# A change to a kernel

A Trainium2 kernel in raw Bass. Each change is traced through the code before it is run; then its result is given, and at the end why.

## The inputs

The reference program's inputs, by name, type and shape:

~~~text
L0_attn_x: float32 [4, 1024, 256]
L0_attn_W_theta: float32 [64, 256]
L0_attn_W_phi: float32 [64, 256]
L0_attn_W_g: float32 [256, 256]
L0_ffn_ln1_w: float32 [256]
L0_ffn_ln2_w: float32 [256]
L0_ffn_wqkv: float32 [384, 256]
L0_ffn_wo: float32 [256, 256]
L0_ffn_gate_w: float32 [8, 256]
L0_ffn_w13: float32 [8, 1024, 256]
L0_ffn_w2: float32 [8, 256, 512]
~~~

## The kernel

This version passes the check below. Parts that the changes do not touch are left out, as marked.

~~~python
from contextlib import ExitStack
import numpy as np
import concourse.bass as bass
from concourse import mybir
F32 = mybir.dt.float32
BF16 = mybir.dt.bfloat16
I32 = mybir.dt.int32
U32 = mybir.dt.uint32
ALU = mybir.AluOpType
ACT = mybir.ActivationFunctionType
AX = mybir.AxisListType
P = 128
NBATCH, SEQ, D = 4, 1024, 256
KD = D // P
TPB = SEQ // P
NTILE = NBATCH * TPB
LATENT = 64
NH, NKV, HD = 16, 4, 16
GRP = NH // NKV
QK = (NH + NKV) * HD
QKV = (NH + 2 * NKV) * HD
NE, TOPK, FFN = 8, 2, 512
KF = FFN // P
EPS = 1e-5
CH = 512
QR = SEQ // CH
TPR = CH // P
THETA = 10000.0
HK = NKV * HD // 2
KPARTS = (3, 2, 1)
STACK = sum(KPARTS) * HD
NMAX = 2
NPACK = 1 + GRP
MASKED = -1e38
NSTACK = 3
GROUPS = ((0,), (1,), (2,), (3,))
RW = D + 2
NOWHERE = 1 << 20
PAD_BLOCKS = 4
NBLK, NYOUT, NLABEL = 4, 3, 8
LAST = len(GROUPS) - 1
def split_rows():
    blocks, left = [], [0]
    for gi, g in enumerate(GROUPS):
        n = left[-1] + TOPK * len(g) * SEQ
        blocks.append((n + NE * (P - 1)) // P if gi == LAST else -(-(n - NE * (P - 1)) // P))
        left.append(n - blocks[-1] * P)
    return blocks, left[:-1]
NB, LEFT = split_rows()
NLEFT = max(LEFT) // P
assert all(n in (0, NLEFT * P) for n in LEFT)
MOST = 16
assert all(LEFT[gi] + len(g) * SEQ <= MOST * P for gi, g in enumerate(GROUPS))
WORK = [(gi, c) for gi in range(len(GROUPS)) for c in range(NB[gi])]
HEAD_GROUPS = [(b, g) for b in range(NBATCH) for g in range(NKV)]
def max_units(r):
    if r:
        return [(jj, hh, 1, CH, (jj + 1) * P) for jj in range(TPR) for hh in range(GRP)]
    units = []
    for jj in range(TPR):
        w = (jj + 1) * P
        nh = GRP if jj < 2 else 2
        units += [(jj, h0, nh, w if jj < 2 else CH, w) for h0 in range(0, GRP, nh)]
    return units
def max_banks(r, u):
    return 1 if not r and max_units(r)[u][0] == 0 else 2
def heads_in(r, kt):
    n = min(GRP, CH // (CH - max(kt * P - r * CH, 0)))
    return n, range(0, GRP, n)
KEYS = ((0, 1, 2, 3), (4, 0, 5, 1, 6, 2, 7, 3))
def all_scored(b, g, r, kt):
    return ("score", b, g, r, kt, heads_in(r, kt)[1][-1])
RSQRT_STEPS = 11
NORM1_STEPS, NORM2_STEPS, NORM3_STEPS = RSQRT_STEPS + 2, RSQRT_STEPS + 3, RSQRT_STEPS + 1
PROJECT_DUE = ((-900, -800), (-2, 24), (8, 36), (20, 48))
def route_steps(gi):
    return 14, 3 + 1 + 3 + 2 * (gi > 0) + 4 + (2 if gi == LAST else 13) + 6 + (0 if not gi else 8 if gi == LAST else 14), 3
def scatter_steps(gi):
    nt = len(GROUPS[gi]) * TPB
    return [("scatter", gi, 0, c) for c in range(nt)] + [("scatter", gi, TOPK, c) for c in range(NLEFT * (gi > 0))] + [
        ("scatter", gi, 1, c) for c in range(nt)]
LATENCY = 0.15
LANDING = {"load_x": 6.0, "x1_store": 5.0, "x1_load": 6.0, "split_store": 3.2, "stack": 3.5, "maxT": 2.0, "pack": 3.0, "recip_store": 3.5, "spread": 8.0, "base_store": 4.0,
           "fill": 6.0, "carry": 7.0, "w13": 8.0, "w2": 8.0, "scatter": 4.5, "fetch": 5.0, "down": 3.5}
WORK_OF = {
# ... lines 86 to 93 left out
    "norm3": (("DVE", 0.23),), "h2": (("ACT", 0.5),), "fold": (("ACT", 1.05),), "h2T": (("PE", 0.45), ("ACT", 0.65)),
    "gate": (("PE", 0.6), ("DVE", 0.22)), "route": (("DVE", 0.27),), "rank": (("PE", 0.3), ("DVE", 0.6)), "weight": (("DVE", 0.25),),
    "wexp": (("ACT", 0.3),), "scatter": (("POOL", 1.3),), "carry": (("SP", 0.6),), "ids": (("POOL", 0.5),), "fill": (("SP", 0.6),), "w13": (("SP", 0.6),), "w2": (("SP", 0.6),),
    "fetch": (("SP", 0.6),), "label": (("POOL", 0.25),), "blockT": (("PE", 0.25), ("DVE", 0.45)), "gatedT": (("PE", 0.45), ("ACT", 0.62)),
    "down": (("PE", 1.75), ("DVE", 0.5), ("POOL", 1.6))}
def work_of(step):
    stage, *at = step
    if stage == "gram":
        return (("PE", 3.45), ("ACT", 0.65)) if at[1] else (("PE", 3.45),)
    if stage == "split":
        b, c, u, i = at
        return ((("DVE", 0.73) if not b else ("POOL", 1.25), ("ACT", 0.68), ("POOL", 1.2), ("ACT", 0.68), ("DVE", 0.73) if not b else ("POOL", 1.2))[i],)
    if stage == "max":
        b, g, r, u = at
        jj, h0, nh, pitch, w = max_units(r)[u]
        columns = CH + w if r else nh * w
        return ("PE", columns / 2400 + 0.06 * nh), ("DVE", 0.18 + columns / 960)
    if stage in ("score", "pv"):
        b, g, r, kt = at[:4]
        w = CH - max(kt * P - r * CH, 0)
        if stage == "score":
            n = heads_in(r, kt)[0]
            return ("PE", n * w / 2400), ("ACT", 0.19 + n * w / 1200)
        last = kt == KEYS[r][-1]
        return (("PE", 0.17 + w / 600), ("ACT", 0.65)) if last else (("PE", 0.17 + w / 600),)
    if stage == "up":
        return (("PE", 1.75), ("DVE", 0.72)) if at[1] else (("PE", 1.75), ("ACT", 0.62), ("DVE", 0.72))
    return WORK_OF[stage]
ENGINES = ("PE", "DVE", "ACT", "POOL", "SP")
RING = 7
IN_RING = ("pair", "xnT", "gram", "square", "x1", "hT", "v", "k_mm", "q1_mm", "q2_mm", "max", "maxT", "score", "wo", "h2T", "gate", "rank",
           "blockT", "up", "gatedT", "down")
AHEAD = {"DVE": 1.7, "ACT": 1.9}
def plan():
    orders, steps, place = {e: [] for e in ENGINES}, [], {}
    done, count = {}, {}
    clock = dict.fromkeys(ENGINES, 0.0)
    pending = {e: {} for e in ENGINES}
# ... lines 132 to 134 left out
    NEVER = 1e9
    def chunk(b, g, r):
        return (b * NKV + g) * QR + r
    def chunk_at(m):
        return m // QR // NKV, m // QR % NKV, m % QR
    pvs = [("pv", b, g, r, kt) for b, g in HEAD_GROUPS for r in range(QR) for kt in KEYS[r]]
    pv_at = {step: m for m, step in enumerate(pvs)}
    def through(b, g):
        return [all_scored(b, g, QR - 1, last_kt[-1]), ("max", b, g, QR - 1, len(max_units(QR - 1)) - 1)]
    def needs(step):
        stage, *at = step
        b = at[0] if at else 0
        if stage == "load_x":
# ... lines 148 to 180 left out
        if stage in ("k_mm", "q1_mm", "q2_mm"):
# ... lines 182 to 252 left out
        if stage in ("rank", "wexp"):
            return [("route", b, route_steps(b)[0] - 1)]
# ... lines 255 to 276 left out
            return [scatter_steps(gi)[-1]] + [("blockT", b - NBLK), ("label", b - NBLK)] * (b >= NBLK)
        if stage == "label":
            return [("fetch", b)] + [("down", b - NLABEL)] * (b >= NLABEL)
        if stage == "blockT":
            return [("fetch", b)] + [("up", b - 2, 1)] * (b > 1)
        if stage == "up":
            return [("blockT", b), ("fold", KD - 1, NE - 1), ("route", WORK[b][0], sum(route_steps(WORK[b][0])) - 1)] + [("gatedT", b - 2)] * (b > 1)
        if stage == "gatedT":
            return [("up", b, 1)] + [("down", b - 2)] * (b > 1)
        if stage == "down":
            return [("gatedT", b), ("label", b), ("w2", NE - 1)] + [("base_store", GROUPS[WORK[b][0]][-1], TPB - 1)]
        return []
    FILLS = [("fill", i) for i in range(-(-NB[LAST] // PAD_BLOCKS))]
    def spread_over(first, last, steps):
        for i, step in enumerate(steps):
            yield first + (last - first) * i / max(len(steps) - 1, 1), step
    KTS = sum((r + 1) * TPR for r in range(QR))
    WHOLE = NKV * KTS
    def project(b):
        steps = [("load_x", b)]
# ... lines 297 to 309 left out
    def close(b):
        steps = [("xhat", b, j) for j in range(TPB)]
        for j in range(TPB):
            steps += [("wo", b, j), ("square_sum", b, j)]
        steps += [("norm3", b, i) for i in range(NORM3_STEPS)]
        for c in range(TPB // 2):
            steps += [("h2", b, 2 * c), ("h2", b, 2 * c + 1), ("h2T", b, c), ("gate", b, c)]
        return steps
    def route(gi):
        hot = route_steps(gi)[0]
        return [("route", gi, i) for i in range(hot)] + [("wexp", gi), ("rank", gi)] + [("route", gi, i) for i in range(hot, sum(route_steps(gi)))]
    def sent(gi):
        steps = []
        for step in scatter_steps(gi):
            steps += [("weight", gi, step[2])] * (step[3] == 0 and step[2] < TOPK) + [step]
        return steps
    def scores():
        for n, (b, g) in enumerate(HEAD_GROUPS):
            at = n * KTS
            for r in range(QR):
                for kt in KEYS[r]:
                    for hh in heads_in(r, kt)[1]:
                        yield at, ("score", b, g, r, kt, hh)
                    at += 1
    def masks():
        for b, g in HEAD_GROUPS:
            for r in range(QR):
                for kt in [kt for kt in KEYS[r] if kt >= r * TPR]:
                    yield pv_at["pv", b, g, r, kt], ("mask", b, g, r, kt)
    def maxima():
        for n, (b, g) in enumerate(HEAD_GROUPS):
            steps = [s for r in range(QR) for s in [("max", b, g, r, u) for u in range(len(max_units(r)))] + [("maxT", b, g, r)]]
            yield from spread_over((n - 1) * KTS, (n - 1) * KTS + 10, steps)
    def stacks():
        for n, (b, g) in enumerate(HEAD_GROUPS):
            yield from spread_over((n - 1) * KTS - 6, (n - 1) * KTS, [("stack", b, g, c, qp) for c in range(QR) for qp in range(len(KPARTS))])
    def experts():
        n, steps = len(WORK), [("blockT", 0)]
        for w in range(n + 1):
            steps += [("up", w, 0)] * (w < n) + [("gatedT", w - 1)] * (w > 0) + [("blockT", w + 1)] * (w + 1 < n)
            steps += [("up", w, 1)] * (w < n) + [("down", w - 1)] * (w > 0)
        return [(LATER + i, s) for i, s in enumerate(steps)]
    LATER = 1e5
    END = NBATCH * WHOLE
    streams = [(iter([(-1000.0, ("pair",))]), False), (scores(), False), (((pv_at[s] + 1, s) for s in pvs), False), (masks(), False), (maxima(), False),
# ... lines 355 to 359 left out
               (iter([(LATER, ("fold", k, x)) for k in range(KD) for x in range(NE)]), False),
               (iter([(-1.0, ("carry", gi)) for gi in range(1, len(GROUPS))]), False), (iter([(0.0, ("ids", g[0])) for g in GROUPS[1:]]), False),
               (iter([(LATER + w, ("fetch", w)) for w in range(len(WORK))]), False),
               (iter([(0.0, ("label", w)) for w in range(len(WORK))]), False), (iter(experts()), False)]
    for stage in ("recip", "recip_store", "spread", "norm"):
        streams.append((iter([((b * KD + k + 1) * 2 * KTS + 3, (stage, b, k)) for b in range(NBATCH) for k in range(KD)]), False))
    for gi, g in enumerate(GROUPS):
        at = (g[-1] + 1) * WHOLE
        streams += [(spread_over(at + 12, at + 60, route(gi)), False), (iter([(LATER + 100 * (gi == LAST) if step[0] == "scatter" else at + 30, step) for step in sent(gi)]), False)]
    for b in range(NBATCH):
        first, last = PROJECT_DUE[b]
# ... lines 371 to 375 left out
        at = (b + 1) * WHOLE
# ... lines 377 to 383 left out
    def seat(step):
        n = max_banks(*step[3:]) if step[0] == "max" else 1
        at = min(range(RING - n + 1), key=lambda i: max(empty[i:i + n]))
        return at, n
    def ready_at(step):
        ready = 0.0
        for s in needs(step):
            if s not in done:
                return None
            ready = max(ready, done[s] + LATENCY)
        return ready
# ... lines 395 to 397 left out
    while any(heads) or any(q for e in ENGINES for q in pending[e].values()):
        best = None
        picks = {}
        for engine in ENGINES:
            free = max(clock[engine], now)
            for queue in pending[engine].values():
                if queue:
                    ready, due, step, i = queue[0]
                    start = max(clock[engine], ready)
                    key = (0, due, start) if start <= free + 0.05 else (1, start, due)
                    if engine not in picks or key < picks[engine][0]:
                        picks[engine] = key, start, None, due, step, i
# ... lines 410 to 439 left out
        engine, (_, start, n, due, step, i) = best
        chain = work_of(step)
        now = max(now, start)
        end = start + chain[i][1]
# ... lines 444 to 458 left out
            backlog[engine] -= chain[i][1]
        if i + 1 < len(chain):
            following = chain[i + 1][0]
            pending[following].setdefault(step[0], []).append((end + LATENCY, min(due, 0.0) if due >= LATER else due, step, i + 1))
            backlog[following] += chain[i + 1][1]
        else:
            done[step] = end + LANDING.get(step[0], 0.0)
# ... lines 466 to 472 left out
    def __init__(self, engine, sem):
        self.engine, self.sem, self.passed = engine, sem, {}
    def wait_ge(self, name, n):
        if n > self.passed.get(name, 0):
            self.passed[name] = n
            self.engine.wait_ge(self.sem[name], n)
def slot(name, depth, m, parts=1):
    return f"{name}{m % depth}", 16 * parts * (m // depth + 1)
def mega_kernel(nc, x, wtheta, wphi, wgT, ln1, ln2, wqkvT, woT, gateT, w13T, w2T,
                rope_q, rope_k, eye, tri, ids, out):
    with ExitStack() as ctx:
        orders, steps, place = plan()
        nth, last = {}, {}
        for step in steps:
            last[step[0]] = nth[step] = last.get(step[0], 0) + 1
        def sb(name, shape, dt=F32):
            return ctx.enter_context(nc.sbuf_tensor(name, shape, dt))[:]
        def carve(mem, sizes):
            at, views = 0, []
            for n in sizes:
                views.append(mem[:, at:at + n])
                at += n
            assert at <= mem.shape[1], (at, mem.shape)
            return views
        def grid(view, a):
            return view.rearrange("p (a b) -> p a b", a=a)
        w13_mem = sb("w13_mem", [P, KD * NE * 2 * FFN])
        w2_mem = sb("w2_mem", [P, NE * KF * D])
# ... lines 501 to 516 left out
        w13_s = w13_mem.rearrange("p (k n) -> p k n", k=KD)
        stack_n = (GRP + 1) * SEQ
        stack_mem = sb("stack_mem", [P, NSTACK * stack_n // 2])
        stack = [stack_mem.bitcast(BF16)[:, i * stack_n:(i + 1) * stack_n].rearrange("p (r h t) -> p r h t", r=QR, h=GRP + 1)
                 for i in range(NSTACK)]
        probs_mem = sb("probs_mem", [P, 2 * GRP * CH])
# ... lines 523 to 535 left out
        before = sb("before", [P, P], BF16)
# ... lines 537 to 554 left out
        bexp_mem = sb("bexp", [1, sum(NB)], I32)
        bexp = [bexp_mem[:, sum(NB[:i]):sum(NB[:i + 1])] for i in range(len(GROUPS))]
# ... lines 557 to 563 left out
        blockT = [grid(sb(f"blockT{i}", [P, KD * P]), KD) for i in range(2)]
        gated = [sb(f"gated{i}", [P, FFN]) for i in range(2)]
        gatedT = [sb(f"gatedT{i}", [P, FFN]) for i in range(2)]
        youts = [sb(f"yout{i}", [P, D]) for i in range(NYOUT)]
        labels = sb("labels", [P, NLABEL * 2])
        labels = [labels[:, 2 * i:2 * i + 2] for i in range(NLABEL)]
        n8 = TPB * NE
        route_sizes = [n8, n8, n8, n8, n8, 4 * TPB, 2 * TPB, 11 * NE, MOST * NE, NLEFT + 1, max(NB) + 1]
# ... lines 572 to 574 left out
        def hot(gi):
            return routing[gi][4].bitcast(BF16)[:, 0:len(GROUPS[gi]) * TPB * NE]
        def places(gi):
            nt = len(GROUPS[gi]) * TPB
            wk, wts = routing[gi][6], routing[gi][5]
            return (wk[:, 0:nt], wk[:, nt:2 * nt], routing[gi][9][:, 0:NLEFT]), (wts[:, 0:nt], wts[:, nt:2 * nt])
        psum = ctx.enter_context(nc.psum_tensor("psum", [P, 8 * CH], F32))[:]
# ... lines 582 to 592 left out
        turn, free = {}, {}
        for step in steps:
# ... lines 595 to 599 left out
        recips = nc.dram_tensor("recips", [NBATCH * KD, 2 * QR, GRP, CH], F32, kind="Internal").ap()
        parts = [nc.dram_tensor(f"qk_parts{b}", [3, QR, QK, CH], BF16, kind="Internal").ap() for b in range(NBATCH)]
        rows = [nc.dram_tensor(f"routed{i}", [n * P + (LEFT + [0])[i + 1], RW], F32, kind="Internal").ap() for i, n in enumerate(NB)]
# ... lines 603 to 606 left out
        def kview(w):
            return w.rearrange("(k p) n -> p k n", p=P)
        def q_rows(b, qp, c):
            return parts[b][qp, c, 0:NH * HD, :].rearrange("(i g h) t -> g i (h t)", g=NKV, h=GRP)
        names = ["load_eye", "load_latent", "load_wg", "load_wqkv", "load_rope", "load_tri", "load_ids", "load_ln2", "load_wo", "load_gate",
                 "x_half0", "x_half1", "x1_store", "x1_load", "set", "ids", "carry_load", *[f"stack{i}_{c}" for i in range(NSTACK) for c in range(QR)],
                 "pair_mm", "xnT_mm", "gram_mm", "square_mm", "x1_mm", "hT_mm", "v_mm", "k_mm", "q1_mm", "q2_mm", "max_mm", "maxT_mm",
                 "score_mm", "pv_mm", "wo_mm", "h2T_mm", "gate_mm", "rank_mm", "blockT_mm", "up_mm", "gatedT_mm", "down_mm",
                 "pair_out", "xnT_out", "gram_out", "square_out", "hT_out", "v_out", "split_hi", "split_mid", "exp", "pv_out", "h2T_out",
                 "weight_exp", "tanh", "gatedT_out", "xhat", "w13", "gate_w", "square_sum",
                 "const", "wqkv", "stats", "aggr", "norm1", "xn", "x1", "stats2", "aggr2", "norm2", "h", "rope", "split_sum", "split_res", "split_lo",
                 "max", "neg", "recip", "norm", "x2", "norm3", "h2", "logits", "route", "rank_out", "weight",
                 "blockT_out", "gated", "y", "label", "mask", "base", "add_out"]
# ... lines 620 to 622 left out
        sem = {n: ctx.enter_context(nc.semaphore(n)) for n in names}
        def buffer_loaded(q, b, g, r):
            n = b * NKV + g
            for c in range(r + 1):
                q.wait_ge(f"stack{n % NSTACK}_{c}", 16 * 2 * len(KPARTS) * (n // NSTACK + 1))
        def stack_read(q, b, g):
            q.wait_ge("score_mm", nth[all_scored(b, g, QR - 1, KEYS[-1][-1])])
            q.wait_ge("max_mm", nth["max", b, g, QR - 1, len(max_units(QR - 1)) - 1])
        def landed(q, name, depth, n):
            for m in range(max(n - depth, 0), n):
                q.wait_ge(*slot(name, depth, m))
        def split_unit(b, c, u):
            return (b * QR + c) * 3 + u
        def chunk(b, g, r):
            return (b * NKV + g) * QR + r
        def scatters(gi):
            return sum(len(scatter_steps(i)) for i in range(gi + 1))
        def routed(gi, part):
            n = sum(sum(route_steps(i)) for i in range(gi))
            first, second, third = route_steps(gi)
            return n + {"hot": first, "places": first + second, "all": first + second + third}[part]
        block = ctx.enter_context(nc.Block())
        @block.sync
        def _(e):
            q = Queue(e, sem)
            def load_x(b):
                for i in range(2):
                    half = slice(i * TPB // 2, (i + 1) * TPB // 2)
                    q.wait_ge(f"x_half{i}", 16 * b)
                    if b > 1:
                        q.wait_ge("x1_store", 32 * (b - 1))
                        q.wait_ge("h", TPB * (b - 1))
                    e.dma_start(x1[b % 2][:, half], x_v[b][:, half]).then_inc(sem[f"x_half{i}"], 16)
            load_x(0)
            e.dma_start(ident, eye).then_inc(sem["load_eye"], 16)
# ... lines 658 to 669 left out
            def projected():
                q.wait_ge("square_mm", last["square"])
                q.wait_ge("v_mm", last["v"])
                q.wait_ge("q2_mm", last["q2_mm"])
                q.wait_ge("split_lo", last["k_mm"] * 3)
                q.wait_ge("rope", 7 * last["k_mm"])
                landed(q, "split_store", 4, last["k_mm"] * 3)
                q.wait_ge("x1_store", 32 * NBATCH)
            for step in orders["SP"]:
                stage, *at = step
                if stage == "load_x" and at[0]:
                    load_x(at[0])
                elif stage == "x1_store":
                    b, = at
                    q.wait_ge("x1", TPB // 2 * (b + 1))
                    for i in range(2):
                        half = slice(i * TPB // 2, (i + 1) * TPB // 2)
                        e.dma_start(out_v[b][:, half], x1[b % 2][:, half]).then_inc(sem["x1_store"], 16)
                elif stage == "x1_load":
                    b, = at
                    q.wait_ge("x1_store", 32 * (b + 1))
                    landed(q, "base_store", 4, b * TPB)
                    for i in range(2):
                        half = slice(i * TPB // 2, (i + 1) * TPB // 2)
                        e.dma_start(x1_late[:, half], out_v[b][:, half]).then_inc(sem["x1_load"], 16)
                elif stage == "split_store":
                    b, c, u = at
# ... lines 697 to 796 left out
            def setting():
                nonlocal made
                q.wait_ge("set", made)
                made += 1
# ... lines 801 to 886 left out
                    e.tensor_copy(labels[w % NLABEL].bitcast(I32), blocks[w % NBLK].bitcast(I32)[:, D:D + 2]).then_inc(sem["label"], 1)
# ... lines 888 to 898 left out
        def _(e):
            q = Queue(e, sem)
            for step in orders["ACT"]:
# ... lines 902 to 927 left out
                                 ).then_inc(sem["xhat"], 1)
                elif stage == "h2":
# ... lines 930 to 932 left out
                    q.wait_ge("base", nth[step])
                    e.activation(hr, hr, ACT.Copy, scale=rstd2[:, j:j + 1]).then_inc(sem["h2"], 1)
                elif stage == "fold":
                    k, ex = at
                    w = w13_s[:, k, ex * 2 * FFN:(ex + 1) * 2 * FFN]
                    q.wait_ge(*slot("w13_load", 4, nth[step] - 1))
                    q.wait_ge("load_ln2", 16)
                    e.activation(w, w, ACT.Copy, scale=ln2_s[:, k:k + 1]).then_inc(sem["w13"], 1)
                elif stage == "square_sum":
                    b, j = at
                    q.wait_ge("x2", nth[step])
                    q.wait_ge("norm3", NORM3_STEPS * (b - 1) + 1)
                    q.wait_ge("square_sum", nth[step] - 1)
                    e.activation(squares, hrow[:, j, 0:D], ACT.Square, accum_out=sumsq[:, j:j + 1]).then_inc(sem["square_sum"], 1)
                elif stage == "xnT":
                    b, c = at
                    q.wait_ge("xnT_mm", nth[step])
                    if b > 1:
                        q.wait_ge("v_mm", b - 1)
                        q.wait_ge("q2_mm", QR * (b - 1))
                    e.activation(xnT[b % 2][:, :, 2 * c * P:(2 * c + 2) * P], grid(turn[step][0], KD), ACT.Copy).then_inc(sem["xnT_out"], 1)
                elif stage == "gram" and at[1] == KD - 1:
                    q.wait_ge("gram_mm", nth[step])
                    e.activation(gram, grid(turn["gram", at[0], 0][0], KD), ACT.Copy).then_inc(sem["gram_out"], 1)
                elif stage == "square":
                    q.wait_ge("square_mm", nth[step])
                    e.activation((gw, mix)[at[1]], grid(turn[step][0], KD), ACT.Copy).then_inc(sem["square_out"], 1)
                elif stage == "hT":
                    b, c = at
                    q.wait_ge("hT_mm", nth[step])
                    q.wait_ge("x1_mm", TPB // 2 * (b + 1))
                    e.activation(hT[b % 2][:, :, 2 * c * P:(2 * c + 2) * P], grid(turn[step][0], KD), ACT.Copy).then_inc(sem["hT_out"], 1)
                elif stage == "v":
                    b, = at
# ... lines 967 to 970 left out
                elif stage == "split" and at[3] in (1, 3):
                    b, c, u, i = at
                    m, n = split_unit(b, c, u), (2 * HK, P, P)[u]
                    if i == 1:
                        q.wait_ge("split_sum", m + 1)
                        q.wait_ge(*slot("split_store", 4, m - 2))
                        e.activation(splits[m % 2][0:n, 0], qk32[m % 2][0:n], ACT.Copy).then_inc(sem["split_hi"], 1)
                    else:
                        q.wait_ge("split_res", m + 1)
                        e.activation(splits[m % 2][0:n, 1], qres[m % 2][0:n], ACT.Copy).then_inc(sem["split_mid"], 1)
                elif stage == "score":
                    b, g, r, kt, hh = at
                    q0, m, n = max(kt * P - r * CH, 0), nth["pv", b, g, r, kt] - 1, heads_in(r, kt)[0]
                    q.wait_ge("score_mm", nth[step])
                    q.wait_ge("pv_mm", m - 1)
                    e.activation(probs[m % 2][:, hh:hh + n, q0:CH], grid(turn[step][0][:, 0:n * (CH - q0)], n), ACT.Exp, scale=float(HD) ** -0.5).then_inc(sem["exp"], 1)
                elif stage == "pv":
                    b, g, r, kt = at
                    if kt == KEYS[r][-1]:
                        m = chunk(b, g, r)
                        q.wait_ge("pv_mm", nth[step])
                        q.wait_ge(*slot("pack", 2, m - 2, NPACK))
                        e.activation(heads_out[m % 2], pv_bank, ACT.Copy).then_inc(sem["pv_out"], 1)
                elif stage == "h2T":
                    q.wait_ge("h2T_mm", nth[step])
                    q.wait_ge("gate_mm", nth[step] - 1)
                    e.activation(h2T, grid(turn[step][0], KD), ACT.Copy).then_inc(sem["h2T_out"], 1)
                elif stage == "wexp":
                    gi, = at
                    d = routing[gi][6][:, 0:len(GROUPS[gi]) * TPB]
                    q.wait_ge("route", routed(gi, "hot"))
                    e.activation(d, d, ACT.Exp).then_inc(sem["weight_exp"], 1)
                elif stage == "up" and at[1] == 0:
                    w, _ = at
                    q.wait_ge("up_mm", nth[step])
                    q.wait_ge("gatedT_mm", w - 1)
                    e.activation(gated[w % 2], turn[step][0], ACT.Tanh, scale=0.5).then_inc(sem["tanh"], 1)
                elif stage == "gatedT":
                    w, = at
                    q.wait_ge("gatedT_mm", w + 1)
                    q.wait_ge("down_mm", w - 1)
                    e.activation(gatedT[w % 2], turn[step][0], ACT.Copy).then_inc(sem["gatedT_out"], 1)
        @block.vector
        def _(e):
            q = Queue(e, sem)
            made = {}
            def in_chain(name):
                q.wait_ge(name, made.get(name, 0))
                made[name] = made.get(name, 0) + 1
# ... lines 1020 to 1037 left out
            def norm1(b):
                q.wait_ge("aggr", TPB * (b + 1))
                q.wait_ge("xn", TPB * (b - 1))
                s, m = rt[:, b % 2], mv[:, b % 2]
                in_chain("norm1")
                e.tensor_scalar(s[:, 1], m[:, :, 1], EPS, None, ALU.add).then_inc(sem["norm1"], 1)
                yield
                yield from rsqrt("norm1", s[:, 0], s[:, 1], s[:, 2], s[:, 3])
                in_chain("norm1")
                e.scalar_tensor_tensor(s[:, 4], m[:, :, 0], -1.0, s[:, 0], ALU.mult, ALU.mult).then_inc(sem["norm1"], 1)
                yield
# ... lines 1049 to 1064 left out
            def norm3(b):
                q.wait_ge("square_sum", TPB * (b + 1))
                q.wait_ge("h2", TPB * b)
                t = rt[:, 2]
                in_chain("norm3")
                e.tensor_scalar(t[:, 1], sumsq, 1.0 / D, EPS, ALU.mult, ALU.add).then_inc(sem["norm3"], 1)
                yield
                yield from rsqrt("norm3", rstd2, t[:, 1], t[:, 2], t[:, 3])
            def route(gi):
                batches = GROUPS[gi]
                nt, nb = len(batches) * TPB, NB[gi]
# ... lines 1076 to 1085 left out
                def by_expert(v):
                    return v.unsqueeze(1).broadcast_to([P, nt, NE])
                def by_row(v):
                    return v.unsqueeze(2).broadcast_to([P, nt, NE])
# ... lines 1090 to 1233 left out
                    def of_left(v):
                        return v.unsqueeze(1).broadcast_to([P, NLEFT, NE])
# ... lines 1236 to 1293 left out
            def go_on(make, *key):
                if (make, key) not in chains:
                    chains[make, key] = make(*key)
                next(chains[make, key])
            for step in orders["DVE"]:
# ... lines 1299 to 1313 left out
                        e.tensor_scalar(gate_s[:, k], gate_s[:, k], ln2_s[:, k:k + 1], None, ALU.mult).then_inc(sem["gate_w"], 1)
# ... lines 1315 to 1401 left out
                elif stage == "wo":
# ... lines 1403 to 1405 left out
                    q.wait_ge("wo_mm", nth[step])
                    q.wait_ge("xhat", t + 1)
                    e.tensor_tensor(hr, turn[step][0][:, 0:D], hr, ALU.add).then_inc(sem["x2"], 1)
                elif stage == "norm3":
                    go_on(norm3, at[0])
                elif stage == "gate":
                    b, c = at
                    q.wait_ge("gate_mm", nth[step])
                    if b > 1:
                        q.wait_ge("route", routed(b - 2, "hot"))
                    e.tensor_copy(logits[:, b % 2 * TPB + 2 * c:b % 2 * TPB + 2 * c + 2], grid(turn[step][0][:, 0:2 * NE], 2)).then_inc(sem["logits"], 1)
                elif stage == "route":
                    go_on(route, at[0])
                elif stage == "rank":
                    gi, = at
                    bk, n8 = turn[step][0], len(GROUPS[gi]) * TPB * NE
                    q.wait_ge("rank_mm", gi + 1)
                    q.wait_ge("route", routed(gi, "hot"))
                    e.tensor_copy(routing[gi][2], bk[:, 0:n8]).then_inc(sem["rank_out"], 1)
                    e.tensor_copy(routing[gi][3], bk[:, n8:2 * n8]).then_inc(sem["rank_out"], 1)
                elif stage == "weight":
                    gi, s = at
                    nt = len(GROUPS[gi]) * TPB
                    q.wait_ge("route", routed(gi, "places"))
                    if s:
                        landed(q, "scatter", 6, nth["scatter", gi, 0, nt - 1])
                    e.tensor_copy(hrow[:, :, D + 1], places(gi)[1][s]).then_inc(sem["weight"], 1)
                elif stage == "blockT":
                    w, = at
                    q.wait_ge("blockT_mm", w + 1)
                    q.wait_ge("up_mm", 2 * (w - 1))
                    e.tensor_copy(blockT[w % 2], grid(turn[step][0][:, 0:KD * P], KD)).then_inc(sem["blockT_out"], 1)
                elif stage == "up":
                    w, half = at
                    if half == 0:
                        q.wait_ge("tanh", w + 1)
                        q.wait_ge("up_mm", nth[step])
                        e.scalar_tensor_tensor(gated[w % 2], gated[w % 2], 1.0, turn[step][0], ALU.add, ALU.mult).then_inc(sem["gated"], 1)
                    else:
                        q.wait_ge("up_mm", nth[step])
                        q.wait_ge("gated", 2 * w + 1)
                        e.tensor_tensor(gated[w % 2], turn[step][0], gated[w % 2], ALU.mult).then_inc(sem["gated"], 1)
                elif stage == "down":
                    w, = at
                    q.wait_ge("down_mm", w + 1)
                    q.wait_ge("add_out", 16 * (w - NYOUT + 1))
                    q.wait_ge("label", w + 1)
                    e.tensor_scalar(youts[w % NYOUT], turn[step][0][:, 0:D], labels[w % NLABEL][:, 1:2], None, ALU.mult).then_inc(sem["y"], 1)
        @block.tensor
        def _(e):
            q = Queue(e, sem)
            offset = {}
            for step in orders["PE"]:
# ... lines 1459 to 1561 left out
                elif stage == "pv":
# ... lines 1563 to 1571 left out
                    for hh in range(GRP):
                        m = e.matmul(pv_bank[32 * hh:32 * hh + HD + 1, q0:CH], v1[:, b, kt, g, :], pb[:, hh, q0:CH], start=(kt == KEYS[r][0]), stop=(kt == KEYS[r][-1]))
                    m.then_inc(sem["pv_mm"], 1)
                elif stage == "wo":
                    b, j = at
# ... lines 1577 to 1588 left out
                elif stage == "gate":
                    b, c = at
                    q.wait_ge("h2T_out", nth[step])
                    q.wait_ge("gate_w", KD)
                    for t in range(2):
                        for k in range(KD):
                            m = e.matmul(bk[:, t * NE:(t + 1) * NE], h2T[:, k, t * P:(t + 1) * P], gate_s[:, k], start=(k == 0), stop=(k == KD - 1))
                    m.then_inc(sem["gate_mm"], 1)
                elif stage == "rank":
                    gi, = at
                    n8 = len(GROUPS[gi]) * TPB * NE
                    q.wait_ge("route", routed(gi, "hot"))
                    q.wait_ge("const", 4)
                    e.matmul(bk[:, 0:n8], before, hot(gi), start=True, stop=True)
# ... lines 1603 to 1609 left out
                elif stage == "up":
# ... lines 1611 to 1613 left out
                    if half == 0:
                        q.wait_ge("route", routed(gi, "all"))
                        q.wait_ge("w13", KD * NE)
                        offset[w] = e.value_load(bexp[gi][0:1, c:c + 1], min_val=0, max_val=(NE - 1) * 2 * FFN)
                    for k in range(KD):
                        m = e.matmul(bk, blockT[w % 2][:, k], w13_s[:, k, bass.ds(offset[w] + half * FFN, FFN)],
                                     start=(k == 0), stop=(k == KD - 1))
                    m.then_inc(sem["up_mm"], 1)
                elif stage == "gatedT":
                    w, = at
                    q.wait_ge("gated", 2 * (w + 1))
                    for k in range(KF):
                        m = e.transpose(bk[:, k * P:(k + 1) * P], gated[w % 2][:, k * P:(k + 1) * P], ident)
                    m.then_inc(sem["gatedT_mm"], 1)
                elif stage == "down":
                    w, = at
                    q.wait_ge("gatedT_out", w + 1)
                    for i in range(4):
                        q.wait_ge(f"w2_load{i}", 16 * (NE // 4))
                    for k in range(KF):
                        m = e.matmul(bk[:, 0:D], gatedT[w % 2][:, k * P:(k + 1) * P], w2_mem[:, bass.ds(offset[w] + k * D, D)],
                                     start=(k == 0), stop=(k == KF - 1))
                    m.then_inc(sem["down_mm"], 1)
def rope_tables():
    inv_freq = (np.float32(1.0) / np.power(np.float32(THETA), np.arange(0, HD, 2, dtype=np.float32) / np.float32(HD))).astype(np.float32)
    freqs = (np.arange(SEQ, dtype=np.float32)[:, None] * inv_freq[None, :]).T
    cos, sin = np.cos(freqs), np.sin(freqs)
    q = np.stack([np.repeat(a, NH, axis=0) for a in (cos, sin)])
    k = np.stack([np.repeat(np.concatenate(a), NKV, axis=0) for a in ((cos, cos), (-sin, sin))])
    return np.ascontiguousarray(q), np.ascontiguousarray(k)
def kernel(L0_attn_x, L0_attn_W_theta, L0_attn_W_phi, L0_attn_W_g, L0_ffn_ln1_w, L0_ffn_ln2_w,
# ... lines 1645 to 1647 left out
    def lay(a):
        return np.ascontiguousarray(np.asarray(a))
# ... lines 1650 to 1664 left out
    args = [nc.dram_tensor(k, v.shape, mybir.dt.from_np(v.dtype), kind="ExternalInput").ap() for k, v in ins.items()]
    out = nc.dram_tensor("out_0", [NBATCH, SEQ, D], F32, kind="ExternalOutput").ap()
# ... lines 1667 to 1670 left out
~~~

## The check

Each version is built for the chip and then run in the instruction-level simulator with its race detector on. The run must end, and the outputs must be finite and agree with the reference within bounds. A version can fail by a data race, a semaphore race, a deadlock, NaN or inf, wrong values, a read of memory that it has not written, or a refusal by the build. The simulator fills memory that was never written with NaN and refuses most reads of bytes that still belong to an earlier tile.

## Change 1, to the kernel above

~~~diff
--- before.py
+++ after.py
@@ -38,6 +38,7 @@
 NOWHERE = 1 << 20
 PAD_BLOCKS = 4
 NBLK, NYOUT, NLABEL = 4, 3, 8
+NSLOT = 4
 LAST = len(GROUPS) - 1
 def split_rows():
     blocks, left = [], [0]
@@ -52,6 +53,7 @@
 MOST = 16
 assert all(LEFT[gi] + len(g) * SEQ <= MOST * P for gi, g in enumerate(GROUPS))
 WORK = [(gi, c) for gi in range(len(GROUPS)) for c in range(NB[gi])]
+STAGED = sum(NB[:2])
 HEAD_GROUPS = [(b, g) for b in range(NBATCH) for g in range(NKV)]
 def max_units(r):
     if r:
@@ -94,7 +96,7 @@
     "norm3": (("DVE", 0.23),), "h2": (("ACT", 0.5),), "fold": (("ACT", 1.05),), "h2T": (("PE", 0.45), ("ACT", 0.65)),
     "gate": (("PE", 0.6), ("DVE", 0.22)), "route": (("DVE", 0.27),), "rank": (("PE", 0.3), ("DVE", 0.6)), "weight": (("DVE", 0.25),),
     "wexp": (("ACT", 0.3),), "scatter": (("POOL", 1.3),), "carry": (("SP", 0.6),), "ids": (("POOL", 0.5),), "fill": (("SP", 0.6),), "w13": (("SP", 0.6),), "w2": (("SP", 0.6),),
-    "fetch": (("SP", 0.6),), "label": (("POOL", 0.25),), "blockT": (("PE", 0.25), ("DVE", 0.45)), "gatedT": (("PE", 0.45), ("ACT", 0.62)),
+    "fetch": (("SP", 0.6),), "label": (("POOL", 0.25),), "blockT": (("PE", 0.25), ("DVE", 0.45)), "gatedT": (("PE", 0.45), ("ACT", 0.62)), "stage_even": (("ACT", 1.25),), "stage_odd": (("DVE", 0.7),),
     "down": (("PE", 1.75), ("DVE", 0.5), ("POOL", 1.6))}
 def work_of(step):
     stage, *at = step
@@ -141,6 +143,8 @@
     pv_at = {step: m for m, step in enumerate(pvs)}
     def through(b, g):
         return [all_scored(b, g, QR - 1, last_kt[-1]), ("max", b, g, QR - 1, len(max_units(QR - 1)) - 1)]
+    def read_gated(w):
+        return [("gatedT", w) if w < STAGED else ("down", w)] if w >= 0 else []
     def needs(step):
         stage, *at = step
         b = at[0] if at else 0
@@ -280,11 +284,16 @@
         if stage == "blockT":
             return [("fetch", b)] + [("up", b - 2, 1)] * (b > 1)
         if stage == "up":
-            return [("blockT", b), ("fold", KD - 1, NE - 1), ("route", WORK[b][0], sum(route_steps(WORK[b][0])) - 1)] + [("gatedT", b - 2)] * (b > 1)
+            return [("blockT", b), ("fold", KD - 1, NE - 1), ("route", WORK[b][0], sum(route_steps(WORK[b][0])) - 1)] + read_gated(b - 2) + (
+                [("stage_even", b), ("stage_odd", b)] if b >= STAGED else [])
+        if stage in ("stage_even", "stage_odd"):
+            gi = WORK[b][0]
+            return [("fold", KD - 1, NE - 1), ("route", gi, sum(route_steps(gi)) - 1)] + through(NBATCH - 1, NKV - 1) + [pvs[-1]] + (
+                [("up", b - NSLOT, 1)] if b - NSLOT >= STAGED else [])
         if stage == "gatedT":
             return [("up", b, 1)] + [("down", b - 2)] * (b > 1)
         if stage == "down":
-            return [("gatedT", b), ("label", b), ("w2", NE - 1)] + [("base_store", GROUPS[WORK[b][0]][-1], TPB - 1)]
+            return [("gatedT", b) if b < STAGED else ("up", b, 1), ("label", b), ("w2", NE - 1)] + [("base_store", GROUPS[WORK[b][0]][-1], TPB - 1)]
         return []
     FILLS = [("fill", i) for i in range(-(-NB[LAST] // PAD_BLOCKS))]
     def spread_over(first, last, steps):
@@ -346,7 +355,7 @@
     def experts():
         n, steps = len(WORK), [("blockT", 0)]
         for w in range(n + 1):
-            steps += [("up", w, 0)] * (w < n) + [("gatedT", w - 1)] * (w > 0) + [("blockT", w + 1)] * (w + 1 < n)
+            steps += [("up", w, 0)] * (w < n) + [("gatedT", w - 1)] * (0 < w <= STAGED) + [("blockT", w + 1)] * (w + 1 < n)
             steps += [("up", w, 1)] * (w < n) + [("down", w - 1)] * (w > 0)
         return [(LATER + i, s) for i, s in enumerate(steps)]
     LATER = 1e5
@@ -360,7 +369,8 @@
                (iter([(LATER, ("fold", k, x)) for k in range(KD) for x in range(NE)]), False),
                (iter([(-1.0, ("carry", gi)) for gi in range(1, len(GROUPS))]), False), (iter([(0.0, ("ids", g[0])) for g in GROUPS[1:]]), False),
                (iter([(LATER + w, ("fetch", w)) for w in range(len(WORK))]), False),
-               (iter([(0.0, ("label", w)) for w in range(len(WORK))]), False), (iter(experts()), False)]
+               (iter([(0.0, ("label", w)) for w in range(len(WORK))]), False),
+               (iter([(LATER + 4 * w - 6, ("stage_even", w)) for w in range(STAGED, len(WORK))]), False), (iter([(LATER + 4 * w - 6, ("stage_odd", w)) for w in range(STAGED, len(WORK))]), False), (iter(experts()), False)]
     for stage in ("recip", "recip_store", "spread", "norm"):
         streams.append((iter([((b * KD + k + 1) * 2 * KTS + 3, (stage, b, k)) for b in range(NBATCH) for k in range(KD)]), False))
     for gi, g in enumerate(GROUPS):
@@ -565,6 +575,8 @@
         gated = [sb(f"gated{i}", [P, FFN]) for i in range(2)]
         gatedT = [sb(f"gatedT{i}", [P, FFN]) for i in range(2)]
         youts = [sb(f"yout{i}", [P, D]) for i in range(NYOUT)]
+        slots = [grid(m[:, i * KD * 2 * FFN:(i + 1) * KD * 2 * FFN], KD) for m in (probs_mem, stack_mem) for i in range(2)]
+        assert len(slots) == NSLOT
         labels = sb("labels", [P, NLABEL * 2])
         labels = [labels[:, 2 * i:2 * i + 2] for i in range(NLABEL)]
         n8 = TPB * NE
@@ -613,7 +625,7 @@
                  "pair_mm", "xnT_mm", "gram_mm", "square_mm", "x1_mm", "hT_mm", "v_mm", "k_mm", "q1_mm", "q2_mm", "max_mm", "maxT_mm",
                  "score_mm", "pv_mm", "wo_mm", "h2T_mm", "gate_mm", "rank_mm", "blockT_mm", "up_mm", "gatedT_mm", "down_mm",
                  "pair_out", "xnT_out", "gram_out", "square_out", "hT_out", "v_out", "split_hi", "split_mid", "exp", "pv_out", "h2T_out",
-                 "weight_exp", "tanh", "gatedT_out", "xhat", "w13", "gate_w", "square_sum",
+                 "weight_exp", "tanh", "gatedT_out", "stage_even", "stage_odd", "xhat", "w13", "gate_w", "square_sum",
                  "const", "wqkv", "stats", "aggr", "norm1", "xn", "x1", "stats2", "aggr2", "norm2", "h", "rope", "split_sum", "split_res", "split_lo",
                  "max", "neg", "recip", "norm", "x2", "norm3", "h2", "logits", "route", "rank_out", "weight",
                  "blockT_out", "gated", "y", "label", "mask", "base", "add_out"]
@@ -628,6 +640,9 @@
         def stack_read(q, b, g):
             q.wait_ge("score_mm", nth[all_scored(b, g, QR - 1, KEYS[-1][-1])])
             q.wait_ge("max_mm", nth["max", b, g, QR - 1, len(max_units(QR - 1)) - 1])
+        def attention_done(q):
+            q.wait_ge("pv_mm", last["pv"])
+            stack_read(q, *HEAD_GROUPS[-1])
         def landed(q, name, depth, n):
             for m in range(max(n - depth, 0), n):
                 q.wait_ge(*slot(name, depth, m))
@@ -1003,13 +1018,23 @@
                 elif stage == "up" and at[1] == 0:
                     w, _ = at
                     q.wait_ge("up_mm", nth[step])
-                    q.wait_ge("gatedT_mm", w - 1)
+                    q.wait_ge(*(("down_mm", w - 1) if w - 2 >= STAGED else ("gatedT_mm", w - 1)))
                     e.activation(gated[w % 2], turn[step][0], ACT.Tanh, scale=0.5).then_inc(sem["tanh"], 1)
                 elif stage == "gatedT":
                     w, = at
                     q.wait_ge("gatedT_mm", w + 1)
                     q.wait_ge("down_mm", w - 1)
                     e.activation(gatedT[w % 2], turn[step][0], ACT.Copy).then_inc(sem["gatedT_out"], 1)
+                elif stage == "stage_even":
+                    w, = at
+                    gi, c = WORK[w]
+                    q.wait_ge("w13", KD * NE)
+                    q.wait_ge("route", routed(gi, "all"))
+                    attention_done(q)
+                    if w - NSLOT >= STAGED:
+                        q.wait_ge("up_mm", 2 * (w - NSLOT + 1))
+                    at_w = e.value_load(bexp[gi][0:1, c:c + 1], min_val=0, max_val=(NE - 1) * 2 * FFN)
+                    e.activation(slots[w % NSLOT][:, 0], w13_s[:, 0, bass.ds(at_w, 2 * FFN)], ACT.Copy).then_inc(sem["stage_even"], 1)
         @block.vector
         def _(e):
             q = Queue(e, sem)
@@ -1451,6 +1476,16 @@
                     q.wait_ge("add_out", 16 * (w - NYOUT + 1))
                     q.wait_ge("label", w + 1)
                     e.tensor_scalar(youts[w % NYOUT], turn[step][0][:, 0:D], labels[w % NLABEL][:, 1:2], None, ALU.mult).then_inc(sem["y"], 1)
+                elif stage == "stage_odd":
+                    w, = at
+                    gi, c = WORK[w]
+                    q.wait_ge("w13", KD * NE)
+                    q.wait_ge("route", routed(gi, "all"))
+                    attention_done(q)
+                    if w - NSLOT >= STAGED:
+                        q.wait_ge("up_mm", 2 * (w - NSLOT + 1))
+                    at_w = e.value_load(bexp[gi][0:1, c:c + 1], min_val=0, max_val=(NE - 1) * 2 * FFN)
+                    e.tensor_copy(slots[w % NSLOT][:, 1], w13_s[:, 1, bass.ds(at_w, 2 * FFN)]).then_inc(sem["stage_odd"], 1)
         @block.tensor
         def _(e):
             q = Queue(e, sem)
@@ -1615,9 +1650,17 @@
                         q.wait_ge("route", routed(gi, "all"))
                         q.wait_ge("w13", KD * NE)
                         offset[w] = e.value_load(bexp[gi][0:1, c:c + 1], min_val=0, max_val=(NE - 1) * 2 * FFN)
-                    for k in range(KD):
-                        m = e.matmul(bk, blockT[w % 2][:, k], w13_s[:, k, bass.ds(offset[w] + half * FFN, FFN)],
-                                     start=(k == 0), stop=(k == KD - 1))
+                    if w < STAGED:
+                        for k in range(KD):
+                            m = e.matmul(bk, blockT[w % 2][:, k], w13_s[:, k, bass.ds(offset[w] + half * FFN, FFN)],
+                                         start=(k == 0), stop=(k == KD - 1))
+                    else:
+                        q.wait_ge("stage_even", w - STAGED + 1)
+                        q.wait_ge("stage_odd", w - STAGED + 1)
+                        for c in range(KF):
+                            for k in range(KD):
+                                m = e.matmul(bk[:, c * P:(c + 1) * P], slots[w % NSLOT][:, k, half * FFN + c * P:half * FFN + (c + 1) * P], blockT[w % 2][:, k],
+                                             start=(k == 0), stop=(k == KD - 1))
                     m.then_inc(sem["up_mm"], 1)
                 elif stage == "gatedT":
                     w, = at
@@ -1627,11 +1670,12 @@
                     m.then_inc(sem["gatedT_mm"], 1)
                 elif stage == "down":
                     w, = at
-                    q.wait_ge("gatedT_out", w + 1)
+                    q.wait_ge(*(("gatedT_out", w + 1) if w < STAGED else ("gated", 2 * (w + 1))))
+                    rowsT = (gatedT if w < STAGED else gated)[w % 2]
                     for i in range(4):
                         q.wait_ge(f"w2_load{i}", 16 * (NE // 4))
                     for k in range(KF):
-                        m = e.matmul(bk[:, 0:D], gatedT[w % 2][:, k * P:(k + 1) * P], w2_mem[:, bass.ds(offset[w] + k * D, D)],
+                        m = e.matmul(bk[:, 0:D], rowsT[:, k * P:(k + 1) * P], w2_mem[:, bass.ds(offset[w] + k * D, D)],
                                      start=(k == 0), stop=(k == KF - 1))
                     m.then_inc(sem["down_mm"], 1)
 def rope_tables():
~~~

### Trace

1. The diff, hunk by hunk.
- New constants `NSLOT = 4` and `STAGED = sum(NB[:2])`.
- `WORK_OF` gains `stage_even` (ACT) and `stage_odd` (DVE).
- `needs` changes for `up` and `down`, gains the two stages, and uses a helper `read_gated`.
- `experts()` emits `gatedT` only up to STAGED; two new streams carry the staging steps.
- `slots` are four views over `probs_mem` and `stack_mem`; two semaphores and `attention_done` are added.
- ACT: the tanh wait switches between `gatedT_mm` and `down_mm`; new `stage_even` branch.
- DVE: new `stage_odd` branch.
- PE: `up` for late blocks uses swapped operands, four 128-column pieces per bank; `down` reads `gated` instead of `gatedT`.

2. Numbers. Group 0: n = 2048, blocks = ceil(1032/128) = 9, left 896. Group 1: n = 2944, ceil(1928/128) = 16, left 896. Group 2 is the same: 16. Group 3: (2944+1016)//128 = 30. `NB` = 9, 16, 16, 30; `WORK` has 71 entries; STAGED = 25. Blocks 25 to 70 (46 of them) are staged, in groups 2 and 3.

3. Do the slots fit? One slot is KD·2·FFN = 2048 fp32, two are 4096. `probs_mem` has 2·4·512 = 4096, an exact fit. `stack_mem` has 3·5120/2 = 7680, so 4096 fits. The tensors are fp32 by `sb`'s default, so the slices are fp32 and aligned. Nothing new is allocated in SBUF.

4. Can a staging write hit live attention data? Slots 0 and 1 lie over probs; exp and mask write them and PE's pv reads them. `q.wait_ge("pv_mm", last["pv"])` waits for all 16·12 = 192 pv steps. Matmuls complete in program order, as the Trainium skill's TensorE page states, so every probs read is finished, and each consumed exp is ordered before its pv. PE's own waits in pv (partly left out) cover exp and mask. Slots 2 and 3 lie over the first 4096 of 7680 words of the stacks. `stack_read(q, *HEAD_GROUPS[-1])` waits for the last score (kt = 3, hh = 3, one head per step) and max unit 15 of the last chunk. Both streams are in order, so earlier head groups are covered, and the stack DMAs precede those reads through `buffer_loaded`. Other aliases in the left-out carve lines are not visible; probs fills its tensor exactly.

5. Slot reuse. Block 25 uses slot 1, 26 slot 2, 27 slot 3, 28 slot 0, 29 slot 1 again. For 29, `w - NSLOT >= STAGED` holds (25) and the wait is `up_mm` ≥ 2·26 = 52. Block w's halves are counts 2w+1 and 2w+2, so 52 is the second half of 25. The last, w = 70, waits for 2·67 = 134, the second half of 66. Both stagers carry this line, so no write overtakes the old reads.

6. Read after staging. PE waits `stage_even` and `stage_odd` ≥ w−24: 1 at w = 25, 46 at w = 70. Each semaphore has one incrementing engine and an ordered stream. ACT writes `[:, 0]` and DVE `[:, 1]`, 1024 columns each: disjoint, together the whole slot. Nothing unwritten is read.

7. The staging source. `w13_s[:, k, bass.ds(at_w, 2 * FFN)]` has a maximum start of 7168, end 8192 = NE·2·FFN, in bounds. ACT and DVE both wait `w13` ≥ 16 for the folds, which are never rewritten in the printed lines. `bexp` is read after `route` reaches `routed(gi, "all")`, the wait PE uses for the same load. PE does 71 loads with values kept; ACT and DVE do 46 each. An fp32 SBUF-to-SBUF copy is a legal operand form on both engines.

8. Are the swapped operands right? A matmul computes lhsT.T @ rhs. lhsT is the slot, [d, 128 ffn columns]; rhs is `blockT[w % 2][:, k]`, [d, 128 rows]. Output piece c is [ffn in chunk c, rows], summed over k. For half 1 the start is 512 + c·128, end at most 1024. Down then takes `gated[:, k*P:(k+1)*P]` as [ffn chunk k, rows] against `w2_mem` at `offset[w] + k * D`, which is exactly what `gatedT` held. Output stays [rows, D], so the per-row label is still correct. Tanh and the products are elementwise, indifferent to layout.

9. Four accumulation groups share one bank. Does a later `start` spoil an earlier piece? The PSUM page says it clears bits across the bank, not data. Piece c finishes both k before c+1 begins, so no open group loses bits. Readers wait for `up_mm`, incremented on the final matmul.

10. `for c in range(KF)` reuses the name c. The `value_load` using c comes before the loop, in half 0 only. Where c is set lies in left-out lines 1611 to 1613; the unstaged text used `gi` and `c` in the same place. `offset[w]` is still loaded for every w, so `down` has its register.

11. `gated` reuse. Tanh at w = 25 and 26 follows blocks 23 and 24, which still transpose: `gatedT_mm` ≥ 24, then 25, and exactly 25 transposes exist. At w = 27, `down_mm` ≥ 26, which is down of block 25. At w = 70, `down_mm` ≥ 69, down of 68. Down itself waits `gated` ≥ 2(w+1), DVE's second product. The boundary is clean.

12. Could it deadlock? `experts()` at w = 25: up(25,0), gatedT(24), blockT(26), up(25,1), down(24). At w = 26: up(26,0), blockT(27), up(26,1), down(25). up(27,0) needs down(25), already earlier. Each printed wait has a matching entry in `needs`: fold, route, `through`, `pvs[-1]`, up of w−4, and the stages before `up`. DVE waits on its own `route`, which precedes in its order. The planner's selection is partly left out, but it places a step only after its needs.

13. Remaining. `blockT`'s wait `up_mm` ≥ 2(w−1) still covers both halves of w−2. PSUM readers of `up` and `down` banks are unchanged. The two new names are in `names`; the printed list is near a hundred, the left-out extras are not countable.

14. Weighing. No fault is found in printed lines. The riskiest new access is staging into probs and stack memory, closed by `attention_done(q)` together with the `up_mm` wait for reuse. What remains is hidden aliasing of those two tensors or a builder rule. The forecast is a pass.

Verdict before the run: it passes the check (chance of passing: 85 in 100).

### Result

The version deadlocked.

~~~text
DeadlockException: Deadlock detected!
simulate(): machine quiescent with 7 timeline(s) still parked — deadlock:
  Core 0: DVE waits for an instruction of its own.
  Core 0: DVE is stuck at I-9579 (TensorTensor, kernel.py:1472): gated (Sem192) is 140 and must be >= 141. DVE I-9579 (TensorTensor, kernel.py:1472) would add 1, but DVE is stuck at it; 1 more instruction would add to it.
  Core 0: PL is stuck at I-2787 (RegisterMove, just before kernel.py:910): y (Sem193) is 69 and must be >= 70. DVE I-9585 (TensorScalarPtr, kernel.py:1478) would add 1, but comes 3 instructions after I-9579, where DVE is stuck; 1 more instruction would add to it.
  Core 0: PE is stuck at I-19346 (FusedRegOps, just before kernel.py:1678): gated (Sem192) is 140 and must be >= 142. DVE I-9579 (TensorTensor, kernel.py:1472) would add 1, but DVE is stuck at it; 1 more instruction would add to it.
  Core 0: SP is stuck at I-1292 (EventSemaphore, just after kernel.py:805): add_out (Sem197) is 1104 and must be >= 1136. PL I-2788 (DMACopy, kernel.py:910) would add 16, but comes 1 instruction after I-2787, where PL is stuck; 1 more instruction would add to it.
  Core 0: ACT is stuck at I-18751 (EventSemaphore, just after kernel.py:1022): barrier_Pool_Activation_PE_DVE_SP_release (Sem97) is 0 and must be >= 1. PL I-18760 (EventSemaphore) would add 4, but comes 8 instructions after I-2787, where PL is stuck.
~~~

## Trying a fix

DVE is in the half-1 branch of block 70, which needs `gated` ≥ 2·70+1 = 141; blocks 0 to 69 gave 140. Its own half-0 product, the missing 141st, is queued behind it. PE's `down` (142), POOL's `y` (70) and SP's `add_out` (1136) follow. `pending` appends the next stage when a step is picked. Half 0 started at s on PE reaches ACT at s+1.90; half 1 starts on PE at s+1.75 and, likely picked first, enters DVE's `up` list first. Earlier blocks have `blockT(w+1)` between the halves. Block 70 has none, and the change to `experts()` removed `gatedT(69)` there. The last half 1 must be planned after half 0's product. An edge in `needs` guarantees that without disturbing the other 70 blocks.

~~~diff
--- before.py
+++ after.py
@@ -286,5 +286,5 @@
         if stage == "up":
             return [("blockT", b), ("fold", KD - 1, NE - 1), ("route", WORK[b][0], sum(route_steps(WORK[b][0])) - 1)] + read_gated(b - 2) + (
-                [("stage_even", b), ("stage_odd", b)] if b >= STAGED else [])
+                [("stage_even", b), ("stage_odd", b)] if b >= STAGED else []) + [("up", b, 0)] * (at[1] == 1 and b == len(WORK) - 1)
         if stage in ("stage_even", "stage_odd"):
             gi = WORK[b][0]
~~~

`done` holds `("up", 70, 0)` only after its DVE link is picked, so half 1 cannot enter DVE's list earlier. No cycle arises: half 0 needs neither `down(69)` nor half 1. No tile, semaphore or wait count is added, and plans for blocks 0 to 69 stay as they were up to this point. The old run reached the last block without a race report; wrong values at the final comparison are the remaining risk. Chance of passing: 88 in 100.

The patched version passed the check.

The run confirms that the new edge cures the fault on its own; no chip ran the patched version. The report shows half 1 ahead of half 0 on DVE; that the planner picked half 1 on PE before half 0's ACT part still rests on left-out selection lines. "Without disturbing the other 70 blocks" goes too far: `experts()` puts `down(69)` behind the held step. In the plan half 1 starts only after half 0's DVE part; the edge itself adds no semaphore wait on the engines. Block 0 and blocks 26 to 69 still have only `blockT(w + 1)` between their halves; the edge could cover them.

## Why change 1 failed

An engine with a strict FIFO queue cannot pass a waiting instruction to reach the one behind it that would raise its semaphore. The Trainium skill's TensorE page gives VectorE such a queue, so a chip would hang too (not run). The wait in DVE's half-1 branch is older than the change. What protected it at the last block was the `gatedT` step between the halves, not an entry in `needs`.

The trace in hindsight. Step 12 failed. It said "Each printed wait has a matching entry in `needs`". `q.wait_ge("gated", 2 * w + 1)` had none: `needs` for `("up", b, 1)` did not name `("up", b, 0)`. The step wrote out only the order of `experts()`, which orders only the first, PE part of each step; the two chains in `work_of` differ by an ACT part.

Step 12 wrote that list out at w = 25 and 26, where `blockT(w + 1)` still parts the halves. At w = 70 the conditions `* (0 < w <= STAGED)` and `* (w + 1 < n)` leave `up(70, 0)` and `up(70, 1)` adjacent. That could be read before the run.

Step 11's `gated` counts are right, but it assumed that the two DVE products behind them were queued in order. Step 14 built on step 12: it found no fault in the printed lines, and its list of what remained left out the order of DVE's queue. Step 9, on the pieces that share a bank, holds.

To carry over. When a change removes a step that lay between two steps which reach one engine through different chains, check at every trip, the first and the last included, that the planner still queues them in the order their same-engine semaphore wait assumes. An entry in `needs` for that dependency makes the order certain.
